# A change to a kernel

A Trainium2 kernel in Tile for eight cores. Each change is traced through the code before it is run; then its result is given, and at the end why.

## The kernel

This version passes the check below. Parts that the changes do not touch are left out, as marked.

~~~python
import numpy as np
import ml_dtypes
import concourse.bass as bass
import concourse.tile as tile
from concourse import mybir
from concourse.kernels.custom_comms.mesh import tile_mesh_allgather_device
F32 = mybir.dt.float32
F32R = mybir.dt.float32r
F16 = mybir.dt.float16
BF = mybir.dt.bfloat16
ALU = mybir.AluOpType
ACTF = mybir.ActivationFunctionType
AX = mybir.AxisListType
NEG = -30000.0
GROUPS = [list(range(8))]
T, D, NB = 2048, 128, 16
E = 16
def input_shard_spec():
    return {}
def _tables():
    bf = ml_dtypes.bfloat16
    half = 4
# ... lines 23 to 37 left out
    tri01 = (k <= q).astype(np.float32)
# ... lines 39 to 45 left out
    return c(idf), c(csz), c(cb), c(mk.astype(bf))
def rev(ap):
    dims = [list(d) for d in ap.ap]
    st, n = dims[-1]
    dims[-1] = [-st, n]
    return bass.AP(ap.tensor, ap.offset + st * (n - 1), dims)
def bc(ap, shape):
    return ap.to_broadcast(list(shape))
def kernel(tc, ins, outs):
    nc = tc.nc
    V, S, G, PE, SP = nc.vector, nc.scalar, nc.gpsimd, nc.tensor, nc.sync
    out = outs[0]
    I = {k.replace("L0_", ""): v for k, v in ins.items()}
# ... lines 59 to 65 left out
    with es:
        cp = es.enter_context(tc.sbuf_pool(name="const", bufs=1))
        wk = es.enter_context(tc.sbuf_pool(name="work", bufs=2))
        one = es.enter_context(tc.sbuf_pool(name="one", bufs=1))
        pid = nc.partition_id()
        S.preload_act_table_set("natural_log_exp_and_others")
        msA = es.enter_context(ExitStack())
        msA.enter_context(tc.manual_schedule(engines={mybir.EngineType.SP, mybir.EngineType.DVE, mybir.EngineType.PE, mybir.EngineType.Activation, mybir.EngineType.Pool}))
        xsrc = I["attn_a_x"][0, :, :].rearrange("(b p) c -> p b c", p=128)
        offs = (pid, 15 - pid)
        xo = cp.tile([128, 2, 128], BF, name="xo")
        x_sb = cp.tile([128, NB, 128], BF, name="x_sb")
        cb = cp.tile([128, 384], BF, name="cb")
        Wraw = cp.tile([128, 212], BF, name="Wraw")
        bia = cp.tile([1, 356], BF, name="bia")
        csz = cp.tile([128, 24, 8], F32, name="csz")
        identf_t = cp.tile([128, 128], F32, name="identf")
        S.dma_start(out=cb[:], in_=cb_d[:, :])
        for i in range(4):
            SP.dma_start(out=x_sb[:, 4 * i:4 * i + 4, :], in_=xsrc[:, 4 * i:4 * i + 4, :])
        S.dma_start(out=Wraw[:, 20:148], in_=I["attn_a_Wq"][:, :])
        S.dma_start(out=Wraw[:, 0:8], in_=I["attn_a_Wk"][:, :])
        S.dma_start(out=Wraw[:, 12:20], in_=I["attn_a_Wv"][:, :])
        S.dma_start(out=csz[:], in_=csz_d[:, :, :])
        for nm, a, b in (("attn_a_bk", 0, 8), ("attn_a_bv", 12, 20), ("attn_a_bq", 20, 148),
                         ("attn_a_bo", 212, 340), ("ffn_gates", 340, 356)):
            G.dma_start(out=bia[:, a:b], in_=I[nm][:].unsqueeze(0))
        SP.dma_start(out=identf_t[:], in_=cf_d[:, :])
        for k in range(2):
            SP.dma_start(out=xo[:, k:k + 1, :], in_=xsrc[:, bass.ds(offs[k], 1), :])
        identf = identf_t[:]
        cenf = cp.tile([128, 128], F32, name="cenf")
        ident = cb[:, 0:128]
        cen = cb[:, 128:256]
        tri01 = cb[:, 256:384]
        Wo = cp.tile([128, 128], BF, name="Wo")
        sim = cp.tile([128, E], BF, name="sim")
        WU = cp.tile([128, 64, 4], BF, name="WU")
        WV = cp.tile([128, 256], BF, name="WV")
        WtF = cp.tile([128, 128], BF, name="WtF")
        W64 = cp.tile([64, 64 + 64 + 64 + 128], BF, name="W64")
        mask = cp.tile([128, 2, 8, 128], BF, name="mask")
        Wp = {}
        for nm in ("q", "k", "v", "o"):
            Wp[nm] = cp.tile([128, E, 128], BF, name="Wp_" + nm)
        eps = cp.tile([128, 4], F32, name="eps")
        ones_b = cp.tile([128, 128], BF, name="ones_b")
        ones_f = cp.tile([128, 128], F32, name="ones_f")
        QTOK = cp.tile([128, 16, 64], BF, name="QTOK")
        KZ = cp.tile([128, 24, 64], BF, name="KZ")
        VZ = cp.tile([128, 24, 34], F32R, name="VZ")
        KT = cp.tile([128, 18, 128], BF, name="KT")
        QT = cp.tile([128, 2048], BF, name="QT")
# ... lines 119 to 127 left out
        G.tensor_copy(out=VZ[:, 0:8, 16:17], in_=bc(ones_f[:, 0:1].unsqueeze(1), (128, 8, 1)))
        G.tensor_copy(out=VZ[:, 8:24, 33:34], in_=bc(ones_f[:, 0:1].unsqueeze(1), (128, 16, 1)))
        G.memset(KT[64:128], 0.0)
        G.memset(QT[64:128], 0.0)
        wq3 = Wraw[:, 20:148].rearrange("p (h d) -> p h d", d=8)
        wr3 = Wraw[:, 148:212].rearrange("p (h d) -> p h d", d=4)
        psA = es.enter_context(ExitStack())
        pS = psA.enter_context(tc.psum_pool(name="pS", bufs=2))
        pO = psA.enter_context(tc.psum_pool(name="pO", bufs=1))
        xT = cp.tile([128, NB, 128], BF, name="xT")
        st = cp.tile([128, NB, 6], F32, name="st")
        Wc_ps = pS.tile([128, 1024], F32, name="Wc_ps", tag="S")
        Wc = cp.tile([128, 212], BF, name="Wc")
        Wl = cp.tile([128, 212], BF, name="Wl")
        for i in range(4):
            xT_ps = pO.tile([128, 1024], BF, name="xT_ps%d" % i, tag="o%d" % i)
            for j in range(4):
                PE.transpose(xT_ps[:, j * 128:(j + 1) * 128], x_sb[:, 4 * i + j, :], ident)
            if i == 3:
                PE.matmul(Wc_ps[:, 0:212], lhsT=cen, rhs=Wraw[:], start=True, stop=True)
            S.copy(out=xT[:, 4 * i:4 * i + 4, :], in_=xT_ps[:, 0:512].rearrange("p (b c) -> p b c", c=128))
            for j in range(4):
                V.bn_stats(out=st[:, 4 * i + j, :], in_=x_sb[:, 4 * i + j, :])
            if i == 2:
                for dst, src in ((Wraw[:, 8:10], Wraw[:, 2:4]), (Wraw[:, 10:12], Wraw[:, 0:2]),
                                 (wr3[:, :, 0:2], wq3[:, :, 2:4]), (wr3[:, :, 2:4], wq3[:, :, 0:2])):
                    V.tensor_copy(out=dst, in_=src)
        S.copy(out=Wc[:], in_=Wc_ps[:, 0:212])
        bq3 = bia[:, 20:148].rearrange("p (h d) -> p h d", d=8)
        br3 = bia[:, 148:212].rearrange("p (h d) -> p h d", d=4)
        for dst, src in ((bia[:, 8:10], bia[:, 2:4]), (bia[:, 10:12], bia[:, 0:2]),
                         (br3[:, :, 0:2], bq3[:, :, 2:4]), (br3[:, :, 2:4], bq3[:, :, 0:2])):
            G.tensor_copy(out=dst, in_=src)
        d1 = cp.tile([128, NB], F32, name="d1")
        d2 = cp.tile([128, NB], F32, name="d2")
        rz = cp.tile([128, 24], F32, name="rz")
        V.tensor_tensor(out=d1[:], in0=st[:, :, 1], in1=st[:, :, 4], op=ALU.subtract)
        V.tensor_tensor(out=d2[:], in0=st[:, :, 2], in1=st[:, :, 5], op=ALU.add)
        V.scalar_tensor_tensor(out=d1[:], in0=d1[:], scalar=32.0, in1=d1[:], op0=ALU.mult, op1=ALU.mult)
        V.tensor_tensor(out=d2[:], in0=d2[:], in1=d1[:], op=ALU.add)
        S.activation(out=d1[:], in_=d2[:], func=ACTF.Ln, scale=1.0 / 128.0, bias=eps[:, 0:1])
        S.activation(out=rz[:, 8:24], in_=d1[:], func=ACTF.Exp, scale=-0.5)
        S.activation(out=rz[:, 0:8], in_=rev(d1[:, 0:8]), func=ACTF.Exp, scale=-0.5)
        V.tensor_tensor(out=Wl[:], in0=Wc_ps[:, 0:212], in1=Wc[:], op=ALU.subtract)
        kv_ps = pS.tile([128, 1024], F32, name="kv_ps", tag="S")
        kv3 = kv_ps[:, 0:768].rearrange("p (b c) -> p b c", c=32)
        for z in list(range(8, 24)) + list(range(8)):
            b = 7 - z if z < 8 else z - 8
            PE.matmul(kv3[:, z, 0:20], lhsT=xT[:, b, :], rhs=Wc[:, 0:20], start=True, stop=False)
            PE.matmul(kv3[:, z, 0:20], lhsT=xT[:, b, :], rhs=Wl[:, 0:20], start=False, stop=True)
        bi_ps = pO.tile([128, 512], F32, name="bi_ps", tag="o0")
        PE.matmul(bi_ps[:, 0:356], lhsT=ones_b[0:1, :], rhs=bia[:], start=True, stop=True)
        bib = cp.tile([128, 356], F32, name="bib")
        S.copy(out=bib[:], in_=bi_ps[:, 0:356])
        xTo = cp.tile([128, 2, 128], BF, name="xTo")
        for k in range(2):
            V.tensor_copy(out=xTo[:, k:k + 1, :], in_=xT[:, bass.ds(offs[k], 1), :])
        q_ps = pO.tile([128, 512], F32, name="q_ps", tag="o1")
# ... lines 186 to 188 left out
        warm = pO.tile([128, 512], F32, name="warm", tag="o2")
        def warm_up(n):
            for _ in range(n):
                PE.matmul(warm[:], lhsT=ident, rhs=x_sb[:, 0:4, :].rearrange("p a b -> p (a b)"), start=True, stop=True)
        warm_up(5)
        kv = cp.tile([128, 24, 12], F32, name="kv")
        vz = cp.tile([128, 24, 8], F32, name="vz")
        S.copy(out=vz[:], in_=kv3[:, :, 12:20])
        V.tensor_tensor(out=kv[:], in0=kv3[:, :, 0:12], in1=bc(rz[:].unsqueeze(2), (128, 24, 12)), op=ALU.mult)
        V.tensor_tensor(out=kv[:], in0=kv[:], in1=bc(bib[:, 0:12].unsqueeze(1), (128, 24, 12)), op=ALU.add)
        G.tensor_tensor(out=vz[:], in0=vz[:], in1=bc(rz[:].unsqueeze(2), (128, 24, 8)), op=ALU.mult)
        G.tensor_tensor(out=vz[:], in0=vz[:], in1=bc(bib[:, 12:20].unsqueeze(1), (128, 24, 8)), op=ALU.add)
# ... lines 201 to 203 left out
        Vw = cp.tile([128, 17, 34], F32R, name="Vw")
        kr = cp.tile([128, 24, 2, 4], F32, name="kr")
        V.tensor_tensor(out=kr[:, :, 0, :], in0=kv[:, :, 0:4], in1=csz[:, :, 0:4], op=ALU.mult)
        V.tensor_tensor(out=kr[:, :, 1, :], in0=kv[:, :, 8:12], in1=csz[:, :, 4:8], op=ALU.mult)
        V.tensor_tensor(out=kv[:, :, 0:4], in0=kr[:, :, 0, :], in1=kr[:, :, 1, :], op=ALU.add)
# ... lines 209 to 213 left out
        Kw = cp.tile([128, 18, 64], BF, name="Kw")
        G.memset(Kw[:, 17:18, :], 0.0)
        V.tensor_copy(out=Kw[:, 0:17, :], in_=KZ[:, bass.ds(7 - pid, 17), :])
        kt_ps = pS.tile([128, 2048], BF, name="kt_ps", tag="S")
        kt3 = kt_ps[:].rearrange("p (g c) -> p g c", c=128)
        KT4 = KT[:].rearrange("p (g i) c -> p g i c", i=2)
        for g in range(9):
            PE.transpose(kt3[:, g, :], Kw[:, 2 * g:2 * g + 2, :].rearrange("p a b -> p (a b)"), ident)
        S.copy(out=KT4[0:64, :, 0, :], in_=kt3[0:64, 0:9, :])
        S.copy(out=KT4[0:64, :, 1, :], in_=kt3[64:128, 0:9, :])
        rso = cp.tile([128, 2], F32, name="rso")
        cso = cp.tile([128, 2, 8], F32, name="cso")
# ... lines 226 to 228 left out
        qn = cp.tile([128, 2, 192], F32, name="qn")
# ... lines 230 to 234 left out
        qt = cp.tile([128, 2, 2, 16, 4], F32, name="qt")
        V.tensor_tensor(out=qt[:, 0], in0=q0[:, :, :, 0:4], in1=bc(cso[:, :, 0:4].unsqueeze(2), (128, 2, 16, 4)), op=ALU.mult)
        V.tensor_tensor(out=qt[:, 1], in0=qr0, in1=bc(cso[:, :, 4:8].unsqueeze(2), (128, 2, 16, 4)), op=ALU.mult)
        V.tensor_tensor(out=q0[:, :, :, 0:4], in0=qt[:, 0], in1=qt[:, 1], op=ALU.add)
        for k in range(2):
# ... lines 240 to 242 left out
            V.tensor_tensor(out=QTOK[:, :, c + 8:c + 16], in0=q0[:, k], in1=QTOK[:, :, c:c + 8], op=ALU.subtract)
        G.tensor_copy(out=Vw[:], in_=VZ[:, bass.ds(7 - pid, 17), :])
        warm_up(5)
        QT4 = QT[:].rearrange("p (g i c) -> p g i c", i=2, c=128)
        for hf in range(2):
            qt_ps = pO.tile([128, 1024], BF, name="qt_ps%d" % hf, tag="o%d" % (3 * hf))
            qt3 = qt_ps[:].rearrange("p (g c) -> p g c", c=128)
            gs = slice(4 * hf, 4 * hf + 4)
            for g in range(4):
                PE.transpose(qt3[:, g, :], QTOK[:, 2 * (4 * hf + g):2 * (4 * hf + g) + 2, :].rearrange("p a b -> p (a b)"), ident)
            V.tensor_copy(out=QT4[0:64, gs, 0, :], in_=qt3[0:64, 0:4, :])
            S.copy(out=QT4[0:64, gs, 1, :], in_=qt3[64:128, 0:4, :])
        SP.dma_start(out=sim[:], in_=I["ffn_sim_matrix"][:, :])
        SP.dma_start(out=WU[:], in_=I["attn_b_W_U"][:, :, :])
        SP.dma_start(out=WV[:], in_=bc(I["attn_b_W_V"][:, :].flatten().unsqueeze(0), (128, 256)))
        SP.dma_start(out=WtF[:, 0:64], in_=I["attn_b_W_toP"][:, :])
        SP.dma_start(out=WtF[:, 64:128], in_=I["attn_b_W_F"][:, :])
# ... lines 260 to 264 left out
        for nm in ("k", "v", "q", "o"):
# ... lines 266 to 268 left out
        O_t = [pO.tile([128, 512], F32, name="O%d" % c, tag="o%d" % c) for c in range(4)]
        order = [1, 2, 0, 3, 4, 5, 16] + list(range(6, 16))
        def av(P, s, cp_, first, last):
            for j in range(2):
                PE.matmul(O_t[2 * cp_ + j][0:34, :], lhsT=Vw[:, s, :], rhs=P[:, j * 512:(j + 1) * 512], start=first, stop=last)
        pend = []
        navs = [0, 0]
        def flush(n):
            while len(pend) > n:
                P, s, cp_ = pend.pop(0)
                navs[cp_] += 1
                av(P, s, cp_, navs[cp_] == 1, navs[cp_] == 17)
        sg = cp.tile([128, E], F32, name="sg")
        simf = cp.tile([128, E], F32, name="simf")
        sim2 = cp.tile([128, E], F32, name="sim2")
        simn = cp.tile([128, E], F32, name="simn")
        simc = cp.tile([128, E], F32, name="simc")
        Y = cp.tile([128, 64, 4], F32, name="Y")
        Weff = cp.tile([128, 64], F32, name="Weff")
        W64f = cp.tile([64, 320], F32, name="W64f")
        WuF = cp.tile([128, 128], F32, name="WuF")
        Wtf = cp.tile([128, 128], F32, name="Wtf")
        WCF = cp.tile([64, 128], F32, name="WCF")
        Wof = cp.tile([128, 128], F32, name="Wof")
        xob = cp.tile([128, 2, 128], F32, name="xob")
        identh_t = cp.tile([128, 128], F16, name="identh")
        identh = identh_t[:]
        big = cp.tile([128, 2, 8], F32, name="big")
        G.memset(big[:], 3.0e38)
        zz = cp.tile([64, 128], F32, name="zz")
        G.memset(zz[:], 0.0)
        G.tensor_scalar(out=cenf[:], in0=identf, scalar1=-1.0 / 128.0, scalar2=None, op0=ALU.add)
        for s in order:
            for cp_ in range(2):
                s_ps = pS.tile([128, 1024], F32, name="s_ps", tag="S")
                for j in range(2):
                    c = 2 * cp_ + j
                    PE.matmul(s_ps[:, j * 512:(j + 1) * 512], lhsT=KT[:, s, :],
                              rhs=QT[:, c * 512:(c + 1) * 512], start=True, stop=True)
                P = wk.tile([128, 1024], F32R, name="P", bufs=6)
                S.activation(out=P[:], in_=s_ps[:], func=ACTF.Exp, scale=scA)
                if s in (0, 16):
                    V.tensor_tensor(out=P[:].rearrange("p (a b) -> p a b", b=128), in0=P[:].bitcast(F32).rearrange("p (a b) -> p a b", b=128),
                                    in1=bc(tri01.unsqueeze(1), (128, 8, 128)), op=ALU.mult)
                pend.append((P, s, cp_))
                flush(3)
            if s == 4:
                S.activation(out=sg[:], in_=bib[:, 340:356], func=ACTF.Exp, scale=-1.0)
                V.tensor_scalar(out=sg[:], in0=sg[:], scalar1=1.0, scalar2=None, op0=ALU.add)
                V.reciprocal(out=sg[:], in_=sg[:])
                V.tensor_copy(out=simf[:], in_=sim[:])
                V.tensor_tensor(out=sim2[:], in0=simf[:], in1=simf[:], op=ALU.mult)
# ... lines 321 to 325 left out
                V.tensor_copy(out=Wof[:], in_=Wo[:])
                V.tensor_tensor(out=xob[:], in0=xo[:], in1=bc(bib[:, 212:340].unsqueeze(1), (128, 2, 128)), op=ALU.add)
                V.tensor_copy(out=identh, in_=ident)
        flush(0)
        oS = cp.tile([34, 2048], F32, name="oS")
        for c in range(4):
            (S.copy if c % 2 else V.tensor_copy)(out=oS[:, c * 512:(c + 1) * 512], in_=O_t[c][0:34, :])
        ot_ps = pS.tile([128, 1024], F32, name="ot_ps", tag="S")
        ot3 = ot_ps[:].rearrange("p (h c) -> p h c", c=64)
        for h in range(16):
            PE.transpose(ot3[:, h, 0:34], oS[:, h * 128:(h + 1) * 128], identf[0:34, 0:34])
        ot4 = ot3[:, :, 0:34].rearrange("p h (k c) -> p h k c", k=2)
        rl = cp.tile([128, 16, 2], F32, name="rl")
        lA = cp.tile([128, 16, 2], F32, name="lA")
        oN = cp.tile([128, 2, 16, 8], F32, name="oN")
        oLo = cp.tile([128, 2, 16, 8], F32, name="oLo")
        for k in range(2):
            S.copy(out=oLo[:, k], in_=ot3[:, :, 17 * k + 8:17 * k + 16])
        V.reciprocal(out=rl[:], in_=ot4[:, :, :, 16])
        oT_ps = pO.tile([128, 512], F32, name="oT_ps", tag="o0")
        oT = cp.tile([128, 256], F32, name="oT")
        for k in range(2):
            V.tensor_tensor(out=oN[:, k], in0=ot3[:, :, 17 * k:17 * k + 8], in1=oLo[:, k], op=ALU.add)
            V.tensor_tensor(out=oN[:, k], in0=oN[:, k], in1=bc(rl[:, :, k:k + 1], (128, 16, 8)), op=ALU.mult)
            PE.transpose(oT_ps[:, k * 128:(k + 1) * 128], oN[:, k].rearrange("p a b -> p (a b)"), identf)
            S.copy(out=oT[:, k * 128:(k + 1) * 128], in_=oT_ps[:, k * 128:(k + 1) * 128])
        S.copy(out=lA[:], in_=ot4[:, :, :, 16])
        pr_ps = pO.tile([128, 512], F32, name="pr_ps", tag="o1")
        x1 = cp.tile([128, 2, 128], F32, name="x1")
        for k in range(2):
            sl_ = slice(k * 128, (k + 1) * 128)
            PE.matmul(pr_ps[:, sl_], lhsT=oT[:, sl_], rhs=Wof[:], start=True, stop=True)
            V.tensor_tensor(out=x1[:, k, :], in0=pr_ps[:, sl_], in1=xob[:, k, :], op=ALU.add)
        ss_ps = pO.tile([128, 512], F32, name="ss_ps", tag="o2")
        PE.matmul(ss_ps[:, 0:E], lhsT=ones_f[:], rhs=sim2[:], start=True, stop=True)
        S.activation(out=sim2[:], in_=ss_ps[:, 0:E], func=ACTF.Ln, bias=eps[:, 1:2])
        S.activation(out=sim2[:], in_=sim2[:], func=ACTF.Exp, scale=-0.5)
        G.tensor_tensor(out=simn[:], in0=simf[:], in1=sim2[:], op=ALU.mult)
        PE.matmul(ss_ps[:, 64:64 + E], lhsT=cenf[:], rhs=simn[:], start=True, stop=True)
        S.copy(out=simc[:], in_=ss_ps[:, 64:64 + E])
        wt_ps = pO.tile([128, 512], F32, name="wt_ps", tag="o3")
        PE.transpose(wt_ps[0:64, 0:128], Weff[:], identf)
        PE.transpose(wt_ps[0:64, 128:192], W64f[:, 128:192], identf[0:64, 0:64])
        WT = cp.tile([64, 192], F32, name="WT")
        S.copy(out=WT[:], in_=wt_ps[0:64, 0:192])
        wf_ps = pO.tile([128, 512], F32, name="wf_ps", tag="o0")
        PE.matmul(wf_ps[:, 0:64], lhsT=WT[:, 0:128], rhs=W64f[:, 64:128], start=True, stop=True)
        PE.matmul(wf_ps[:, 64:192], lhsT=WT[:, 0:128], rhs=W64f[:, 192:320], start=True, stop=True)
        PE.matmul(wf_ps[0:64, 192:320], lhsT=WT[:, 128:192], rhs=W64f[:, 192:320], start=True, stop=True)
        S.copy(out=WuF[:, 0:64], in_=wf_ps[:, 0:64])
        S.copy(out=Wtf[:], in_=wf_ps[:, 64:192])
        S.copy(out=WCF[:], in_=wf_ps[0:64, 192:320])
        msA.close()
        psA.close()
        ENG = {mybir.EngineType.DVE, mybir.EngineType.PE, mybir.EngineType.Activation}
        def stats(xin, l2):
            s6 = wk.tile([128, 2, 6], F32, name="s6")
            mv = wk.tile([128, 2, 2], F32, name="mv")
            for k in range(2):
                V.bn_stats(out=s6[:, k, :], in_=xin[:, k, :])
            for k in range(2):
                V.bn_aggr(out=mv[:, k, :], in_=s6[:, k, :])
            lnv = wk.tile([128, 2], F32, name="lnv")
            rs = wk.tile([128, 2], F32, name="rs")
            riv = None
            if l2:
                lnw = wk.tile([128, 2], F32, name="lnw")
                riv = wk.tile([128, 2], F32, name="riv")
                S.activation(out=lnw[:], in_=mv[:, :, 1], func=ACTF.Ln, scale=128.0, bias=eps[:, 2:3])
                S.activation(out=riv[:], in_=lnw[:], func=ACTF.Exp, scale=-0.5)
            S.activation(out=lnv[:], in_=mv[:, :, 1], func=ACTF.Ln, bias=eps[:, 0:1])
            S.activation(out=rs[:], in_=lnv[:], func=ACTF.Exp, scale=-0.5)
            nm = wk.tile([128, 2], F32, name="nm")
            V.scalar_tensor_tensor(out=nm[:], in0=mv[:, :, 0], scalar=-1.0, in1=rs[:], op0=ALU.mult, op1=ALU.mult)
            return rs, riv, nm
        def ffn(xin, xout, L, M, li):
            st_ = ExitStack()
            with st_:
                st_.enter_context(tc.manual_schedule(engines=ENG))
                pp = st_.enter_context(tc.psum_pool(name="ffn_ps%d" % li, bufs=1))
                xr_ps = pp.tile([128, 512], F32, name="xr_ps", tag="b0")
                xrT = wk.tile([128, 256], F32, name="xrT")
                lg_ps = pp.tile([128, 512], F32, name="lg_ps", tag="b1")
                for k in range(2):
                    sl = slice(k * 128, (k + 1) * 128)
                    PE.transpose(xr_ps[:, sl], xin[:, k, :], identf)
                    S.copy(out=xrT[:, sl], in_=xr_ps[:, sl])
                    PE.matmul(lg_ps[:, k * 16:(k + 1) * 16], lhsT=xrT[:, sl], rhs=simc[:], start=True, stop=True)
                rs, riv, nm = stats(xin, True)
                lg = wk.tile([128, 2, 16], F32, name="lg")
                for k in range(2):
                    V.scalar_tensor_tensor(out=lg[:, k, :], in0=lg_ps[:, k * 16:(k + 1) * 16], scalar=riv[:, k:k + 1], in1=sg[:],
                                           op0=ALU.mult, op1=ALU.subtract)
                m8 = wk.tile([128, 2, 8], F32, name="m8")
                for k in range(2):
                    V.max(out=m8[:, k, :], in_=lg[:, k, :])
                npm = wk.tile([128, 2], F32, name="npm")
                V.tensor_scalar(out=npm[:], in0=m8[:, :, 0], scalar1=0.0, scalar2=-1.0, op0=ALU.max, op1=ALU.mult)
                V.tensor_copy(out=big[:, :, 0:2], in_=m8[:, :, 0:2])
                ex = wk.tile([128, 2, 16], F32, name="ex")
                for k in range(2):
                    S.activation(out=ex[:, k, :], in_=lg[:, k, :], func=ACTF.Exp, bias=npm[:, k:k + 1])
                ia = wk.tile([128, 2], F32, name="ia")
                V.tensor_scalar(out=ia[:], in0=m8[:, :, 0], scalar1=0.0, scalar2=None, op0=ALU.is_le)
                rep = wk.tile([128, 2, 16], F32, name="rep")
                for k in range(2):
                    V.match_replace(out=rep[:, k, :], in_to_replace=big[:, k, :], in_values=lg[:, k, :], imm_value=-3.0e38)
                tm = wk.tile([128, 2, 16], F32, name="tm")
                V.tensor_tensor(out=tm[:], in0=rep[:], in1=lg[:], op=ALU.not_equal)
                pe_ = wk.tile([128, 2, 16], F32, name="pe_")
                V.scalar_tensor_tensor(out=pe_[:], in0=lg[:], scalar=0.0, in1=ex[:], op0=ALU.is_gt, op1=ALU.mult)
                val = wk.tile([128, 2, 16], F32, name="val")
                sm = wk.tile([128, 2], F32, name="sm")
# ... lines 439 to 442 left out
                rw = wk.tile([128, 2, 16], BF, name="rw")
                V.tensor_tensor(out=rw[:], in0=val[:], in1=bc(sm[:].unsqueeze(2), (128, 2, 16)), op=ALU.mult)
                rt_ps = pp.tile([128, 1024], BF, name="rt_ps", tag="b2")
                for k in range(2):
                    PE.transpose(rt_ps[0:16, k * 128:(k + 1) * 128], rw[:, k, :], ident)
                rwT = wk.tile([16, 256], BF, name="rwT")
                V.tensor_copy(out=rwT[:], in_=rt_ps[0:16, 0:256])
                xn = wk.tile([128, 2, 128], F16, name="xn")
                xt_ps = pp.tile([128, 1024], F16, name="xt_ps", tag="b0")
                xtb = wk.tile([128, 256], F16, name="xtb")
                for k in range(2):
                    S.activation(out=xn[:, k, :], in_=xin[:, k, :], func=ACTF.Identity, scale=rs[:, k:k + 1], bias=nm[:, k:k + 1])
                for k in range(2):
                    PE.transpose(xt_ps[:, k * 128:(k + 1) * 128], xn[:, k, :], identh)
                S.copy(out=xtb[:], in_=xt_ps[:, 0:256])
                RW = wk.tile([128, E, 256], F16, name="RW", bufs=1)
                xs = wk.tile([128, E, 256], F16, name="xs", bufs=1)
                k_ps = pp.tile([128, 512], F32, name="k_ps", tag="b1")
                v_ps = pp.tile([128, 512], F32, name="v_ps", tag="b2")
                q_ps = pp.tile([128, 512], F32, name="q_ps", tag="b0")
                kst = wk.tile([128, 256], F16, name="kst")
                vst = wk.tile([128, 2, 128], F16, name="vst")
                qst = wk.tile([128, 256], F16, name="qst")
                Kall = wk.tile([128, 8, 256], F16, name="Kall", bufs=1)
                Vall = wk.tile([128, 8, 2, 128], F16, name="Vall", bufs=1)
                def spread(g):
                    rb = pp.tile([128, 512], F32, name="rb", tag="rb", bufs=4)
                    for j in range(2):
                        PE.matmul(rb[:, j * 256:(j + 1) * 256], lhsT=bc(ident[0:16, 2 * g + j:2 * g + j + 1], (16, 128)), rhs=rwT[:],
                                  start=True, stop=True)
                    gs = slice(2 * g, 2 * g + 2)
                    (V.tensor_copy if g in (2, 6) else S.copy)(out=RW[:, gs, :], in_=rb[:].rearrange("p (a b) -> p a b", b=256))
                    V.tensor_tensor(out=xs[:, gs, :], in0=RW[:, gs, :], in1=bc(xtb[:].unsqueeze(1), (128, 2, 256)), op=ALU.mult)
# ... lines 476 to 494 left out
            with st_:
                st_.enter_context(tc.manual_schedule(engines=ENG))
                pp = st_.enter_context(tc.psum_pool(name="ffa_ps%d" % li, bufs=1))
                PA = wk.tile([128, 8, 256], BF, name="PA", bufs=1)
                PB = wk.tile([128, 8, 128], BF, name="PB", bufs=1)
                scF = float(1.0 / np.sqrt(128.0))
                o_ps = pp.tile([128, 512], F32, name="o_ps", tag="o")
                l_ps = pp.tile([128, 512], F32, name="l_ps", tag="l")
                for g in range(4):
                    sa = pp.tile([128, 512], F32, name="sa", tag="sa%d" % g)
                    sa3 = sa[:].rearrange("p (a b) -> p a b", b=256)
                    PE.matmul(sa3[:, :, 0:128], lhsT=ident, rhs=mask[:, 0, 2 * g:2 * g + 2, :], start=True, stop=False, skip_group_check=True)
                    for j in range(2):
                        R = 2 * g + j
                        PE.matmul(sa3[:, j, :], lhsT=Kall[:, R, 0:128], rhs=qst[:], start=False, stop=True, skip_group_check=True)
                    S.activation(out=PA[:, 2 * g:2 * g + 2, :], in_=sa3, func=ACTF.Exp, scale=scF)
                for g in range(2):
                    sb = pp.tile([128, 512], F32, name="sb", tag="sb%d" % g)
                    sb3 = sb[:].rearrange("p (a b) -> p a b", b=128)
                    PE.matmul(sb3, lhsT=ident, rhs=mask[:, 1, 4 * g:4 * g + 4, :], start=True, stop=False, skip_group_check=True)
                    for j in range(4):
                        R = 4 * g + j
# ... lines 517 to 525 left out
                aoT = wk.tile([128, 256], BF, name="aoT")
# ... lines 527 to 532 left out
                as_ = wk.tile([128, E, 256], BF, name="as_", bufs=1)
                y_ps = [pp.tile([128, 512], F32, name="y_ps%d" % k, tag="sa%d" % k) for k in range(2)]
                rlf = wk.tile([128, 2], F32, name="rlf")
# ... lines 536 to 548 left out
        x2 = cp.tile([128, 2, 128], F32, name="x2")
        L1 = cp.tile([128, 2], F32, name="L1")
        L2 = cp.tile([128, 2], F32, name="L2")
        M1 = cp.tile([128, 3], F32, name="M1")
        M2 = cp.tile([128, 3], F32, name="M2")
        ffn(x1, x2, L1, M1, 1)
        x3 = cp.tile([128, 2, 128], F32, name="x3")
        st_ = ExitStack()
        with st_:
# ... lines 558 to 560 left out
            xn = wk.tile([128, 2, 128], F32, name="xnb")
            xt_ps = pp.tile([128, 512], F32, name="xts_ps", tag="a")
            xt = wk.tile([128, 256], F32, name="xts")
            F_ps = pp.tile([128, 512], F32, name="F_ps", tag="F")
            u_ps = pp.tile([128, 512], F32, name="u_ps", tag="u")
# ... lines 566 to 575 left out
            h_ps = pp.tile([128, 512], F32, name="h_ps", tag="h")
            def sigm(out, z, nm_):
                t = wk.tile([64, 256], F32, name=nm_)
                S.activation(out=t[:], in_=z, func=ACTF.Exp, scale=-1.0)
                S.activation(out=t[:], in_=t[:], func=ACTF.Ln, bias=eps[0:64, 3:4])
                S.activation(out=out, in_=t[:], func=ACTF.Exp, scale=-1.0)
            Fg = wk.tile([64, 256], F32, name="Fg")
            sigm(Fg[:], F_ps[0:64, 0:256], "f1")
            z_ps = pp.tile([128, 512], F32, name="z_ps", tag="F")
# ... lines 585 to 587 left out
            lam = wk.tile([64, 256], F32, name="lam")
            sigm(lam[:], z_ps[0:64, 0:256], "f2")
            PS = wk.tile([64, 2, 256], F32, name="PS")
            ends = wk.tile([64, 2, 2], F32, name="ends")
# ... lines 592 to 600 left out
            eall = wk.tile([64, 8, 4], F32, name="eall")
            tile_mesh_allgather_device(tc, eall[:], ends[:].rearrange("p a b -> p (a b)"), "R p f -> S p R f", replica_groups=GROUPS, stream="k")
            pz = wk.tile([64, 2, 16], F32, name="pz")
# ... lines 604 to 606 left out
            car = wk.tile([64, 17], F32, name="car")
            V.memset(car[:, 0:1], 0.0)
            V.tensor_tensor_scan(out=car[:, 1:17], data0=pz[:, 0, :], data1=pz[:, 1, :], initial=0.0, op0=ALU.mult, op1=ALU.add)
            co = wk.tile([64, 2], F32, name="co")
            V.tensor_copy(out=co[:, 0:1], in_=car[:, bass.ds(pid, 1)])
            V.tensor_copy(out=co[:, 1:2], in_=car[:, bass.ds(15 - pid, 1)])
            cb2 = wk.tile([64, 256], F32, name="cb2")
# ... lines 614 to 619 left out
        x4 = cp.tile([128, 2, 128], BF, name="x4")
        ffn(x3, x4, L2, M2, 2)
        fin = cp.tile([128, 8, 2, 128], BF, name="fin")
# ... lines 623 to 629 left out
~~~

## The check

Each version is built for the chip and then run in the instruction-level simulator with its race detector on. The run must end, and the outputs must be finite and agree with the reference within bounds. A version can fail by a data race, a semaphore race, a deadlock, NaN or inf, wrong values, a read of memory that it has not written, or a refusal by the build. The simulator fills memory that was never written with NaN and refuses most reads of bytes that still belong to an earlier tile. Tile gives a tile its slot at its first write; tiles of one tag take their slots in the order in which the code first writes them, while other ready work may be reordered; a deadlock over slots is found when the kernel is built.

## Change 1, to the kernel above

~~~diff
--- before.py
+++ after.py
@@ -68,7 +68,6 @@
         wk = es.enter_context(tc.sbuf_pool(name="work", bufs=2))
         one = es.enter_context(tc.sbuf_pool(name="one", bufs=1))
         pid = nc.partition_id()
-        S.preload_act_table_set("natural_log_exp_and_others")
         msA = es.enter_context(ExitStack())
         msA.enter_context(tc.manual_schedule(engines={mybir.EngineType.SP, mybir.EngineType.DVE, mybir.EngineType.PE, mybir.EngineType.Activation, mybir.EngineType.Pool}))
         xsrc = I["attn_a_x"][0, :, :].rearrange("(b p) c -> p b c", p=128)
@@ -86,9 +85,11 @@
         S.dma_start(out=Wraw[:, 20:148], in_=I["attn_a_Wq"][:, :])
         S.dma_start(out=Wraw[:, 0:8], in_=I["attn_a_Wk"][:, :])
         S.dma_start(out=Wraw[:, 12:20], in_=I["attn_a_Wv"][:, :])
+        for nm, a, b in (("attn_a_bk", 0, 8), ("attn_a_bv", 12, 20), ("attn_a_bq", 20, 148)):
+            S.dma_start(out=bia[:, a:b], in_=I[nm][:].unsqueeze(0))
         S.dma_start(out=csz[:], in_=csz_d[:, :, :])
-        for nm, a, b in (("attn_a_bk", 0, 8), ("attn_a_bv", 12, 20), ("attn_a_bq", 20, 148),
-                         ("attn_a_bo", 212, 340), ("ffn_gates", 340, 356)):
+        S.preload_act_table_set("natural_log_exp_and_others")
+        for nm, a, b in (("attn_a_bo", 212, 340), ("ffn_gates", 340, 356)):
             G.dma_start(out=bia[:, a:b], in_=I[nm][:].unsqueeze(0))
         SP.dma_start(out=identf_t[:], in_=cf_d[:, :])
         for k in range(2):
@@ -108,6 +109,12 @@
         Wp = {}
         for nm in ("q", "k", "v", "o"):
             Wp[nm] = cp.tile([128, E, 128], BF, name="Wp_" + nm)
+        def warmer(pool, tag="warm"):
+            w = pool.tile([128, 512], F32, name="warm", tag=tag)
+            def run(n):
+                for _ in range(n):
+                    PE.matmul(w[:], lhsT=ident, rhs=x_sb[:, 0:4, :].rearrange("p a b -> p (a b)"), start=True, stop=True)
+            return run
         eps = cp.tile([128, 4], F32, name="eps")
         ones_b = cp.tile([128, 128], BF, name="ones_b")
         ones_f = cp.tile([128, 128], F32, name="ones_f")
@@ -132,13 +139,16 @@
         wq3 = Wraw[:, 20:148].rearrange("p (h d) -> p h d", d=8)
         wr3 = Wraw[:, 148:212].rearrange("p (h d) -> p h d", d=4)
         psA = es.enter_context(ExitStack())
-        pS = psA.enter_context(tc.psum_pool(name="pS", bufs=2))
+        pS = psA.enter_context(tc.psum_pool(name="pS", bufs=3))
         pO = psA.enter_context(tc.psum_pool(name="pO", bufs=1))
         xT = cp.tile([128, NB, 128], BF, name="xT")
         st = cp.tile([128, NB, 6], F32, name="st")
-        Wc_ps = pS.tile([128, 1024], F32, name="Wc_ps", tag="S")
+        Wc_ps = pS.tile([128, 512], F32, name="Wc_ps", tag="S")
         Wc = cp.tile([128, 212], BF, name="Wc")
         Wl = cp.tile([128, 212], BF, name="Wl")
+        for dst, src in ((Wraw[:, 8:10], Wraw[:, 2:4]), (Wraw[:, 10:12], Wraw[:, 0:2]),
+                         (wr3[:, :, 0:2], wq3[:, :, 2:4]), (wr3[:, :, 2:4], wq3[:, :, 0:2])):
+            G.tensor_copy(out=dst, in_=src)
         for i in range(4):
             xT_ps = pO.tile([128, 1024], BF, name="xT_ps%d" % i, tag="o%d" % i)
             for j in range(4):
@@ -148,10 +158,6 @@
             S.copy(out=xT[:, 4 * i:4 * i + 4, :], in_=xT_ps[:, 0:512].rearrange("p (b c) -> p b c", c=128))
             for j in range(4):
                 V.bn_stats(out=st[:, 4 * i + j, :], in_=x_sb[:, 4 * i + j, :])
-            if i == 2:
-                for dst, src in ((Wraw[:, 8:10], Wraw[:, 2:4]), (Wraw[:, 10:12], Wraw[:, 0:2]),
-                                 (wr3[:, :, 0:2], wq3[:, :, 2:4]), (wr3[:, :, 2:4], wq3[:, :, 0:2])):
-                    V.tensor_copy(out=dst, in_=src)
         S.copy(out=Wc[:], in_=Wc_ps[:, 0:212])
         bq3 = bia[:, 20:148].rearrange("p (h d) -> p h d", d=8)
         br3 = bia[:, 148:212].rearrange("p (h d) -> p h d", d=4)
@@ -169,16 +175,16 @@
         S.activation(out=rz[:, 8:24], in_=d1[:], func=ACTF.Exp, scale=-0.5)
         S.activation(out=rz[:, 0:8], in_=rev(d1[:, 0:8]), func=ACTF.Exp, scale=-0.5)
         V.tensor_tensor(out=Wl[:], in0=Wc_ps[:, 0:212], in1=Wc[:], op=ALU.subtract)
-        kv_ps = pS.tile([128, 1024], F32, name="kv_ps", tag="S")
-        kv3 = kv_ps[:, 0:768].rearrange("p (b c) -> p b c", c=32)
+        kv_ps = pS.tile([128, 512], F32, name="kv_ps", tag="S")
+        kv3 = kv_ps[:, 0:480].rearrange("p (b c) -> p b c", c=20)
         for z in list(range(8, 24)) + list(range(8)):
             b = 7 - z if z < 8 else z - 8
             PE.matmul(kv3[:, z, 0:20], lhsT=xT[:, b, :], rhs=Wc[:, 0:20], start=True, stop=False)
             PE.matmul(kv3[:, z, 0:20], lhsT=xT[:, b, :], rhs=Wl[:, 0:20], start=False, stop=True)
         bi_ps = pO.tile([128, 512], F32, name="bi_ps", tag="o0")
-        PE.matmul(bi_ps[:, 0:356], lhsT=ones_b[0:1, :], rhs=bia[:], start=True, stop=True)
+        PE.matmul(bi_ps[:, 0:212], lhsT=ones_b[0:1, :], rhs=bia[:, 0:212], start=True, stop=True)
         bib = cp.tile([128, 356], F32, name="bib")
-        S.copy(out=bib[:], in_=bi_ps[:, 0:356])
+        S.copy(out=bib[:, 0:212], in_=bi_ps[:, 0:212])
         xTo = cp.tile([128, 2, 128], BF, name="xTo")
         for k in range(2):
             V.tensor_copy(out=xTo[:, k:k + 1, :], in_=xT[:, bass.ds(offs[k], 1), :])
@@ -186,10 +192,7 @@
         for k in range(2):
             PE.matmul(q_ps[:, k * 192:(k + 1) * 192], lhsT=xTo[:, k, :], rhs=Wc[:, 20:212], start=True, stop=False)
             PE.matmul(q_ps[:, k * 192:(k + 1) * 192], lhsT=xTo[:, k, :], rhs=Wl[:, 20:212], start=False, stop=True)
-        warm = pO.tile([128, 512], F32, name="warm", tag="o2")
-        def warm_up(n):
-            for _ in range(n):
-                PE.matmul(warm[:], lhsT=ident, rhs=x_sb[:, 0:4, :].rearrange("p a b -> p (a b)"), start=True, stop=True)
+        warm_up = warmer(pO, "o2")
         warm_up(5)
         kv = cp.tile([128, 24, 12], F32, name="kv")
         vz = cp.tile([128, 24, 8], F32, name="vz")
@@ -214,13 +217,14 @@
         Kw = cp.tile([128, 18, 64], BF, name="Kw")
         G.memset(Kw[:, 17:18, :], 0.0)
         V.tensor_copy(out=Kw[:, 0:17, :], in_=KZ[:, bass.ds(7 - pid, 17), :])
-        kt_ps = pS.tile([128, 2048], BF, name="kt_ps", tag="S")
+        kt_ps = pS.tile([128, 1024], BF, name="kt_ps", tag="S")
+        kt9_ps = pO.tile([128, 1024], BF, name="kt9_ps", tag="m")
         kt3 = kt_ps[:].rearrange("p (g c) -> p g c", c=128)
-        KT4 = KT[:].rearrange("p (g i) c -> p g i c", i=2)
         for g in range(9):
-            PE.transpose(kt3[:, g, :], Kw[:, 2 * g:2 * g + 2, :].rearrange("p a b -> p (a b)"), ident)
-        S.copy(out=KT4[0:64, :, 0, :], in_=kt3[0:64, 0:9, :])
-        S.copy(out=KT4[0:64, :, 1, :], in_=kt3[64:128, 0:9, :])
+            PE.transpose(kt3[:, g, :] if g < 8 else kt9_ps[:, 0:128], Kw[:, 2 * g:2 * g + 2, :].rearrange("p a b -> p (a b)"), ident)
+        for i in range(2):
+            S.copy(out=KT[0:64, 9 * i:9 * i + 8, :], in_=kt3[64 * i:64 * i + 64, :, :])
+        S.copy(out=KT[0:64, 8, :], in_=kt9_ps[0:64, 0:128])
         rso = cp.tile([128, 2], F32, name="rso")
         cso = cp.tile([128, 2, 8], F32, name="cso")
         for k in range(2):
@@ -243,15 +247,14 @@
             V.tensor_tensor(out=QTOK[:, :, c + 8:c + 16], in0=q0[:, k], in1=QTOK[:, :, c:c + 8], op=ALU.subtract)
         G.tensor_copy(out=Vw[:], in_=VZ[:, bass.ds(7 - pid, 17), :])
         warm_up(5)
-        QT4 = QT[:].rearrange("p (g i c) -> p g i c", i=2, c=128)
+        QT3 = QT[:].rearrange("p (n c) -> p n c", c=128)
         for hf in range(2):
             qt_ps = pO.tile([128, 1024], BF, name="qt_ps%d" % hf, tag="o%d" % (3 * hf))
             qt3 = qt_ps[:].rearrange("p (g c) -> p g c", c=128)
-            gs = slice(4 * hf, 4 * hf + 4)
             for g in range(4):
                 PE.transpose(qt3[:, g, :], QTOK[:, 2 * (4 * hf + g):2 * (4 * hf + g) + 2, :].rearrange("p a b -> p (a b)"), ident)
-            V.tensor_copy(out=QT4[0:64, gs, 0, :], in_=qt3[0:64, 0:4, :])
-            S.copy(out=QT4[0:64, gs, 1, :], in_=qt3[64:128, 0:4, :])
+            V.tensor_copy(out=QT3[0:64, 4 * hf:4 * hf + 4, :], in_=qt3[0:64, 0:4, :])
+            S.copy(out=QT3[0:64, 8 + 4 * hf:8 + 4 * hf + 4, :], in_=qt3[64:128, 0:4, :])
         SP.dma_start(out=sim[:], in_=I["ffn_sim_matrix"][:, :])
         SP.dma_start(out=WU[:], in_=I["attn_b_W_U"][:, :, :])
         SP.dma_start(out=WV[:], in_=bc(I["attn_b_W_V"][:, :].flatten().unsqueeze(0), (128, 256)))
@@ -268,16 +271,13 @@
         scA = float(1.0 / np.sqrt(np.float32(8.0)))
         O_t = [pO.tile([128, 512], F32, name="O%d" % c, tag="o%d" % c) for c in range(4)]
         order = [1, 2, 0, 3, 4, 5, 16] + list(range(6, 16))
-        def av(P, s, cp_, first, last):
-            for j in range(2):
-                PE.matmul(O_t[2 * cp_ + j][0:34, :], lhsT=Vw[:, s, :], rhs=P[:, j * 512:(j + 1) * 512], start=first, stop=last)
         pend = []
-        navs = [0, 0]
+        navs = [0] * 4
         def flush(n):
             while len(pend) > n:
-                P, s, cp_ = pend.pop(0)
-                navs[cp_] += 1
-                av(P, s, cp_, navs[cp_] == 1, navs[cp_] == 17)
+                P, sl_, c = pend.pop(0)
+                navs[c] += 1
+                PE.matmul(O_t[c][0:34, :], lhsT=Vw[:, sl_, :], rhs=P[:], start=navs[c] == 1, stop=navs[c] == 17)
         sg = cp.tile([128, E], F32, name="sg")
         simf = cp.tile([128, E], F32, name="simf")
         sim2 = cp.tile([128, E], F32, name="sim2")
@@ -295,24 +295,26 @@
         identh = identh_t[:]
         big = cp.tile([128, 2, 8], F32, name="big")
         G.memset(big[:], 3.0e38)
+        rwT = cp.tile([128, 256], BF, name="rwT")
+        G.memset(rwT[:], 0.0)
         zz = cp.tile([64, 128], F32, name="zz")
         G.memset(zz[:], 0.0)
         G.tensor_scalar(out=cenf[:], in0=identf, scalar1=-1.0 / 128.0, scalar2=None, op0=ALU.add)
         for s in order:
-            for cp_ in range(2):
-                s_ps = pS.tile([128, 1024], F32, name="s_ps", tag="S")
-                for j in range(2):
-                    c = 2 * cp_ + j
-                    PE.matmul(s_ps[:, j * 512:(j + 1) * 512], lhsT=KT[:, s, :],
-                              rhs=QT[:, c * 512:(c + 1) * 512], start=True, stop=True)
-                P = wk.tile([128, 1024], F32R, name="P", bufs=6)
+            for c in range(4):
+                s_ps = pS.tile([128, 512], F32, name="s_ps", tag="S")
+                PE.matmul(s_ps[:], lhsT=KT[:, (s % 2) * 9 + s // 2, :], rhs=QT[:, c * 512:(c + 1) * 512], start=True, stop=True)
+                P = wk.tile([128, 512], F32R, name="P", bufs=10)
                 S.activation(out=P[:], in_=s_ps[:], func=ACTF.Exp, scale=scA)
                 if s in (0, 16):
                     V.tensor_tensor(out=P[:].rearrange("p (a b) -> p a b", b=128), in0=P[:].bitcast(F32).rearrange("p (a b) -> p a b", b=128),
-                                    in1=bc(tri01.unsqueeze(1), (128, 8, 128)), op=ALU.mult)
-                pend.append((P, s, cp_))
-                flush(3)
+                                    in1=bc(tri01.unsqueeze(1), (128, 4, 128)), op=ALU.mult)
+                pend.append((P, s, c))
+                flush(6)
             if s == 4:
+                bo_ps = pO.tile([128, 512], F32, name="bo_ps", tag="m")
+                PE.matmul(bo_ps[:, 0:144], lhsT=ones_b[0:1, :], rhs=bia[:, 212:356], start=True, stop=True)
+                V.tensor_copy(out=bib[:, 212:356], in_=bo_ps[:, 0:144])
                 S.activation(out=sg[:], in_=bib[:, 340:356], func=ACTF.Exp, scale=-1.0)
                 V.tensor_scalar(out=sg[:], in0=sg[:], scalar1=1.0, scalar2=None, op0=ALU.add)
                 V.reciprocal(out=sg[:], in_=sg[:])
@@ -326,55 +328,61 @@
                 V.tensor_copy(out=Wof[:], in_=Wo[:])
                 V.tensor_tensor(out=xob[:], in0=xo[:], in1=bc(bib[:, 212:340].unsqueeze(1), (128, 2, 128)), op=ALU.add)
                 V.tensor_copy(out=identh, in_=ident)
+            if s == 7:
+                ss_ps = pO.tile([128, 512], F32, name="ss_ps", tag="m")
+                PE.matmul(ss_ps[:, 0:E], lhsT=ones_f[:], rhs=sim2[:], start=True, stop=True)
+                S.activation(out=sim2[:], in_=ss_ps[:, 0:E], func=ACTF.Ln, bias=eps[:, 1:2])
+                S.activation(out=sim2[:], in_=sim2[:], func=ACTF.Exp, scale=-0.5)
+                G.tensor_tensor(out=simn[:], in0=simf[:], in1=sim2[:], op=ALU.mult)
+            if s == 8:
+                PE.matmul(ss_ps[:, 64:64 + E], lhsT=cenf[:], rhs=simn[:], start=True, stop=True)
+                V.tensor_copy(out=simc[:], in_=ss_ps[:, 64:64 + E])
+                wt_ps = pO.tile([128, 512], F32, name="wt_ps", tag="m")
+                PE.transpose(wt_ps[0:64, 0:128], Weff[:], identf)
+                PE.transpose(wt_ps[0:64, 128:192], W64f[:, 128:192], identf[0:64, 0:64])
+                WT = cp.tile([64, 192], F32, name="WT")
+                V.tensor_copy(out=WT[:], in_=wt_ps[0:64, 0:192])
+            if s == 9:
+                wf_ps = pO.tile([128, 512], F32, name="wf_ps", tag="m")
+                PE.matmul(wf_ps[:, 0:64], lhsT=WT[:, 0:128], rhs=W64f[:, 64:128], start=True, stop=True)
+                PE.matmul(wf_ps[:, 64:192], lhsT=WT[:, 0:128], rhs=W64f[:, 192:320], start=True, stop=True)
+                PE.matmul(wf_ps[0:64, 192:320], lhsT=WT[:, 128:192], rhs=W64f[:, 192:320], start=True, stop=True)
+                V.tensor_copy(out=WuF[:, 0:64], in_=wf_ps[:, 0:64])
+                V.tensor_copy(out=Wtf[:], in_=wf_ps[:, 64:192])
+                V.tensor_copy(out=WCF[:], in_=wf_ps[0:64, 192:320])
         flush(0)
         oS = cp.tile([34, 2048], F32, name="oS")
         for c in range(4):
             (S.copy if c % 2 else V.tensor_copy)(out=oS[:, c * 512:(c + 1) * 512], in_=O_t[c][0:34, :])
-        ot_ps = pS.tile([128, 1024], F32, name="ot_ps", tag="S")
-        ot3 = ot_ps[:].rearrange("p (h c) -> p h c", c=64)
-        for h in range(16):
-            PE.transpose(ot3[:, h, 0:34], oS[:, h * 128:(h + 1) * 128], identf[0:34, 0:34])
-        ot4 = ot3[:, :, 0:34].rearrange("p h (k c) -> p h k c", k=2)
+        lA = cp.tile([128, 16, 2], F32, name="lA")
         rl = cp.tile([128, 16, 2], F32, name="rl")
-        lA = cp.tile([128, 16, 2], F32, name="lA")
+        oM = cp.tile([128, 16, 2, 16], F32, name="oM")
         oN = cp.tile([128, 2, 16, 8], F32, name="oN")
-        oLo = cp.tile([128, 2, 16, 8], F32, name="oLo")
-        for k in range(2):
-            S.copy(out=oLo[:, k], in_=ot3[:, :, 17 * k + 8:17 * k + 16])
-        V.reciprocal(out=rl[:], in_=ot4[:, :, :, 16])
-        oT_ps = pO.tile([128, 512], F32, name="oT_ps", tag="o0")
         oT = cp.tile([128, 256], F32, name="oT")
-        for k in range(2):
-            V.tensor_tensor(out=oN[:, k], in0=ot3[:, :, 17 * k:17 * k + 8], in1=oLo[:, k], op=ALU.add)
-            V.tensor_tensor(out=oN[:, k], in0=oN[:, k], in1=bc(rl[:, :, k:k + 1], (128, 16, 8)), op=ALU.mult)
+        for i in range(2):
+            ot_ps = pS.tile([128, 512], F32, name="ot_ps", tag="S")
+            ot3 = ot_ps[:].rearrange("p (h c) -> p h c", c=64)
+            for g in range(8):
+                PE.transpose(ot3[:, g, 0:34], oS[:, (8 * i + g) * 128:(8 * i + g + 1) * 128], identf[0:34, 0:34])
+            ot4 = ot3[:, :, 0:34].rearrange("p h (k c) -> p h k c", k=2)
+            hs = slice(8 * i, 8 * i + 8)
+            V.tensor_copy(out=lA[:, hs], in_=ot4[:, :, :, 16])
+            V.reciprocal(out=rl[:, hs], in_=lA[:, hs])
+            V.tensor_tensor(out=oM[:, hs], in0=ot4[:, :, :, 0:16], in1=bc(rl[:, hs].unsqueeze(3), (128, 8, 2, 16)), op=ALU.mult)
+        oT_ps = pS.tile([128, 512], F32, name="oT_ps", tag="S")
+        oM5 = oM[:].rearrange("p (i g) k c -> p i g k c", i=2)
+        oN5 = oN[:].rearrange("p k (g i) d -> p k g i d", i=2)
+        for k in range(2):
+            for i in range(2):
+                V.tensor_tensor(out=oN5[:, k, :, i], in0=oM5[:, i, :, k, 0:8], in1=oM5[:, i, :, k, 8:16], op=ALU.add)
             PE.transpose(oT_ps[:, k * 128:(k + 1) * 128], oN[:, k].rearrange("p a b -> p (a b)"), identf)
             S.copy(out=oT[:, k * 128:(k + 1) * 128], in_=oT_ps[:, k * 128:(k + 1) * 128])
-        S.copy(out=lA[:], in_=ot4[:, :, :, 16])
-        pr_ps = pO.tile([128, 512], F32, name="pr_ps", tag="o1")
+        pr_ps = pS.tile([128, 512], F32, name="pr_ps", tag="S")
         x1 = cp.tile([128, 2, 128], F32, name="x1")
         for k in range(2):
             sl_ = slice(k * 128, (k + 1) * 128)
             PE.matmul(pr_ps[:, sl_], lhsT=oT[:, sl_], rhs=Wof[:], start=True, stop=True)
             V.tensor_tensor(out=x1[:, k, :], in0=pr_ps[:, sl_], in1=xob[:, k, :], op=ALU.add)
-        ss_ps = pO.tile([128, 512], F32, name="ss_ps", tag="o2")
-        PE.matmul(ss_ps[:, 0:E], lhsT=ones_f[:], rhs=sim2[:], start=True, stop=True)
-        S.activation(out=sim2[:], in_=ss_ps[:, 0:E], func=ACTF.Ln, bias=eps[:, 1:2])
-        S.activation(out=sim2[:], in_=sim2[:], func=ACTF.Exp, scale=-0.5)
-        G.tensor_tensor(out=simn[:], in0=simf[:], in1=sim2[:], op=ALU.mult)
-        PE.matmul(ss_ps[:, 64:64 + E], lhsT=cenf[:], rhs=simn[:], start=True, stop=True)
-        S.copy(out=simc[:], in_=ss_ps[:, 64:64 + E])
-        wt_ps = pO.tile([128, 512], F32, name="wt_ps", tag="o3")
-        PE.transpose(wt_ps[0:64, 0:128], Weff[:], identf)
-        PE.transpose(wt_ps[0:64, 128:192], W64f[:, 128:192], identf[0:64, 0:64])
-        WT = cp.tile([64, 192], F32, name="WT")
-        S.copy(out=WT[:], in_=wt_ps[0:64, 0:192])
-        wf_ps = pO.tile([128, 512], F32, name="wf_ps", tag="o0")
-        PE.matmul(wf_ps[:, 0:64], lhsT=WT[:, 0:128], rhs=W64f[:, 64:128], start=True, stop=True)
-        PE.matmul(wf_ps[:, 64:192], lhsT=WT[:, 0:128], rhs=W64f[:, 192:320], start=True, stop=True)
-        PE.matmul(wf_ps[0:64, 192:320], lhsT=WT[:, 128:192], rhs=W64f[:, 192:320], start=True, stop=True)
-        S.copy(out=WuF[:, 0:64], in_=wf_ps[:, 0:64])
-        S.copy(out=Wtf[:], in_=wf_ps[:, 64:192])
-        S.copy(out=WCF[:], in_=wf_ps[0:64, 192:320])
         msA.close()
         psA.close()
         ENG = {mybir.EngineType.DVE, mybir.EngineType.PE, mybir.EngineType.Activation}
@@ -403,6 +411,7 @@
             with st_:
                 st_.enter_context(tc.manual_schedule(engines=ENG))
                 pp = st_.enter_context(tc.psum_pool(name="ffn_ps%d" % li, bufs=1))
+                warm_up = warmer(pp)
                 xr_ps = pp.tile([128, 512], F32, name="xr_ps", tag="b0")
                 xrT = wk.tile([128, 256], F32, name="xrT")
                 lg_ps = pp.tile([128, 512], F32, name="lg_ps", tag="b1")
@@ -410,7 +419,9 @@
                     sl = slice(k * 128, (k + 1) * 128)
                     PE.transpose(xr_ps[:, sl], xin[:, k, :], identf)
                     S.copy(out=xrT[:, sl], in_=xr_ps[:, sl])
-                    PE.matmul(lg_ps[:, k * 16:(k + 1) * 16], lhsT=xrT[:, sl], rhs=simc[:], start=True, stop=True)
+                for k in range(2):
+                    PE.matmul(lg_ps[:, k * 16:(k + 1) * 16], lhsT=xrT[:, k * 128:(k + 1) * 128], rhs=simc[:], start=True, stop=True)
+                warm_up(9)
                 rs, riv, nm = stats(xin, True)
                 lg = wk.tile([128, 2, 16], F32, name="lg")
                 for k in range(2):
@@ -445,13 +456,12 @@
                 rt_ps = pp.tile([128, 1024], BF, name="rt_ps", tag="b2")
                 for k in range(2):
                     PE.transpose(rt_ps[0:16, k * 128:(k + 1) * 128], rw[:, k, :], ident)
-                rwT = wk.tile([16, 256], BF, name="rwT")
-                V.tensor_copy(out=rwT[:], in_=rt_ps[0:16, 0:256])
+                V.tensor_copy(out=rwT[0:16, :], in_=rt_ps[0:16, 0:256])
                 xn = wk.tile([128, 2, 128], F16, name="xn")
                 xt_ps = pp.tile([128, 1024], F16, name="xt_ps", tag="b0")
                 xtb = wk.tile([128, 256], F16, name="xtb")
-                for k in range(2):
-                    S.activation(out=xn[:, k, :], in_=xin[:, k, :], func=ACTF.Identity, scale=rs[:, k:k + 1], bias=nm[:, k:k + 1])
+                S.activation(out=xn[:, 0, :], in_=xin[:, 0, :], func=ACTF.Identity, scale=rs[:, 0:1], bias=nm[:, 0:1])
+                G.tensor_scalar(out=xn[:, 1, :], in0=xin[:, 1, :], scalar1=rs[:, 1:2], scalar2=nm[:, 1:2], op0=ALU.mult, op1=ALU.add)
                 for k in range(2):
                     PE.transpose(xt_ps[:, k * 128:(k + 1) * 128], xn[:, k, :], identh)
                 S.copy(out=xtb[:], in_=xt_ps[:, 0:256])
@@ -468,7 +478,7 @@
                 def spread(g):
                     rb = pp.tile([128, 512], F32, name="rb", tag="rb", bufs=4)
                     for j in range(2):
-                        PE.matmul(rb[:, j * 256:(j + 1) * 256], lhsT=bc(ident[0:16, 2 * g + j:2 * g + j + 1], (16, 128)), rhs=rwT[:],
+                        PE.matmul(rb[:, j * 256:(j + 1) * 256], lhsT=bc(ident[:, 2 * g + j:2 * g + j + 1], (128, 128)), rhs=rwT[:],
                                   start=True, stop=True)
                     gs = slice(2 * g, 2 * g + 2)
                     (V.tensor_copy if g in (2, 6) else S.copy)(out=RW[:, gs, :], in_=rb[:].rearrange("p (a b) -> p a b", b=256))
~~~

### Trace

1. Hunks, in the diff's order.
- `S.preload_act_table_set` moves after the ACT DMA issues, inside the manual schedule.
- Three loads into `bia[0:8]`, `bia[12:20]` and `bia[20:148]` move from the G queue to the S queue. Two loads stay on G.
- `warmer(pool, tag)` replaces the old warm-up function.
- `pS` goes from 2 to 3 buffers of half the size; `Wc_ps`, `kv_ps`, `kt_ps` and `s_ps` shrink to 2 KiB.
- The rotated columns of `Wraw` are copied by G, before the transpose loop.
- `kv3` becomes 24 x 20, packed.
- The bias matmul is split: columns 0:212 early, 212:356 at `s == 4`.
- `kt9_ps` is added under a new tag `m`; `KT` and `QT` become parity-grouped.
- The score loop runs per 512 columns, with 10 P buffers and `flush(6)`.
- Weight products move into the loop at s = 7, 8 and 9, on tag `m`.
- The attention tail uses two `ot_ps` tiles, `oM` and `oN5`.
- ffn gets a warm bank, a full-height `rwT`, half of `xn` on G, and a 128-row spread.

2. PSUM banks. `pS`: 3 slots x 2048 B = 3 banks. `pO`: o0, o1, o2, o3 and m = 5 banks. The sum is 8, and the partition has 8. `kt_ps` is 1024 x 2 B = 2048 B, one bank; `kt9_ps` is the same size. In ffn: b0, b1, b2, four rb and warm = 8. The middle of ffn (before the second `with st_`) is partly left out, so another tag there cannot be excluded; the printed tags fit exactly.

3. Accumulation in `kv3`. Group z covers columns 20z to 20z+19; z = 23 ends at 480, inside 512. Each z issues `start=True`, then `stop=True`, before the next z starts. The Trainium skill (PSUM) states that a starting matmul clears the bank's written bits and not its data, so a later start leaves finished sums alone. Order z = 8, ..., 23, 0, ..., 7 opens one group at a time. The readers `kv3[:, :, 0:12]` and `12:20` match the width of 20.

4. `Wraw`. Are columns 8:12 and 148:212 written before the `Wc_ps` matmul? The four G copies come after the Wq and Wk DMAs in code and before the `i == 3` matmul; 0:8, 12:20 and 20:148 come from DMA. All 212 columns have a writer, and Tile orders the G reads after the DMAs. Source and destination share partitions.

5. `bia` and `bib`. The first matmul reads `bia[:, 0:212]`: DMA gives 0:8, 12:20, 20:148; G copies give 8:12 and 148:212. At `s == 4` the second reads 212:356, from the two G loads. `bib[:, 212:356]` is written by V before `sg` reads 340:356 and `xob` reads 212:340 in the same block. Earlier printed readers stop at column 20; the q bias lines are left out.

6. Could S refuse the bias loads? HWDGE cannot cast. `Wraw`, a BF tile, is already loaded from `attn_a_Wq` by S, and `x_sb` by SP, so those inputs arrive as BF. The dtype of the three biases themselves is not printed; nothing printed sets them apart from the weights. This remains a small uncertainty.

7. `KT` indices. For g = 0..7 the lower half of a transpose is block 2g and the upper half is 2g+1. The copies write `KT[0:64, 0:8]` (even) and `KT[0:64, 9:17]` (odd); `kt9_ps[0:64]` gives index 8, block 16. The reader uses `(s % 2) * 9 + s // 2`: s = 1 gives 9, s = 2 gives 1, s = 16 gives 8, s = 15 gives 16. Index 17 has no lower-half write, and no s reaches it. Rows 64:128 come from the G memset.

8. `QT` order. hf = 0 writes even heads to column blocks 0..3 and odd heads to 8..11; hf = 1 writes 4..7 and 12..15. So block 8i+g holds head 2g+i. `tri01` is broadcast over blocks, four per 512 columns, so permuting heads leaves the mask right.

9. Score loop. First trip s = 1, c = 0: scores go to an S slot, ACT writes P0, pend = 1. At the seventh append `flush(6)` pops P0 with c = 0 into `O_t[0]`, `navs[0] = 1`, start. Live P tiles reach 7, within 10 slots. The fourth `s_ps` waits for ACT to finish reading the first, and ACT needs only an earlier PE matmul. A middle trip, s = 16: V multiplies P by `tri01`, and the consuming matmul is six pushes later. At the end `flush(0)` pops six; each c has 17 pops, so stop falls at the seventeenth. `Vw[:, sl_, :]` still uses unpermuted s, which agrees with the key block.

10. Tag `m` with one buffer: kt9, bo, ss, wt, wf, in code order. The s order visits 4, 5, 16, 6, 7, 8, 9. Does PE wait on something behind it? At s = 8 PE writes `ss_ps[:, 64:80]` after `simn`; V copies `simc`; then the `wt_ps` transposes need that V copy. V needs only the earlier PE matmul. At s = 9 `wf_ps` waits for V's `WT` copy, which the matmul needs anyway. No cycle appears.

11. Sources of those products. `sim2` is set by V at s = 4. `Weff` and `W64f` are created after the earlier omitted blocks, so their writers must lie in the omitted lines inside `s == 4`, before s = 8 in trace order. `cenf` is written by G before the loop. The later names keep shapes: `WT` 64 x 192, `WuF[:, 0:64]`, `Wtf`, `WCF`.

12. Attention tail. For i = 0 the transposes read oS blocks 0..7 (heads 0, 2, ..., 14); for i = 1, blocks 8..15. Each has 34 columns split as k = 2 by 17; column 16 is the denominator. `oM[:, hs]` is 8 x 2 x 16 with one PSUM input. `oN5[:, k, :, i]` puts (g, i) at head 2g+i: i = 1, g = 3 is oM row 11 and head 7. The sum of 0:8 and 8:16 after scaling equals the former scaling after the sum, up to rounding. `lA` now follows the permuted order; a reader of it may sit in the omitted final lines, and none is printed.

13. Slots in the tail: ot0, ot1, oT and pr rotate over three S slots. `pr_ps` reuses a slot whose readers on V feed `oN`, already ahead of it.

14. ffn. `rwT` rows 16:128 are zeroed by G; V rewrites rows 0:16 in each call. The spread's lhsT is column 2g+j of `ident` over 128 rows, which selects row 2g+j; at g = 7, j = 1 that is row 15. Zero rows multiply zeros, so no NaN enters. G's `tensor_scalar` reads SBUF only, with F32 [P,1] scalars `rs` and `nm`, and computes x*rs+nm as the ACT half does; Tile orders it before the transpose. `warm` reads the persistent `x_sb` and `ident`, and nothing reads it. Should its nine matmuls delay anything, only time changes.

15. Space: P falls from 24 KiB to 20 KiB; `oM` adds 2 KiB; `oLo` goes. Growth is negative.

16. Weighing. No certain fault was found. The riskiest new access is the permuted `KT`/`QT` layout, closed by `oN5 = oN[:].rearrange("p k (g i) d -> p k g i d", i=2)` together with the index `(s % 2) * 9 + s // 2`. What remains open is the bias dtype on S and an omitted ffn tag. The forecast is a pass.

Verdict before the run: it passes the check (chance of passing: 84 in 100).

### Result

The version passed the check.

## Why change 1 passed

A near version read memory that it had not written, or went out of bounds:

~~~text
concourse.bass_interp.WorkerFailure: Worker process crashed during simulation: 1 (exit code 1), 2 (exit code 1), 3 (exit code 1), 6 (exit code 1), 7 (exit code 1), 8 (exit code 1)
Worker 1 raised RuntimeError: Attempt to read data for sbuf tensor Wraw_115 (id: 9) accessed memory that's partially uninitialized
(The other workers' errors are in this exception's `raised`, and on stderr.)
~~~

From that version to this one:

~~~diff
--- before.py
+++ after.py
@@ -147,4 +147,7 @@
         Wc = cp.tile([128, 212], BF, name="Wc")
         Wl = cp.tile([128, 212], BF, name="Wl")
+        for dst, src in ((Wraw[:, 8:10], Wraw[:, 2:4]), (Wraw[:, 10:12], Wraw[:, 0:2]),
+                         (wr3[:, :, 0:2], wq3[:, :, 2:4]), (wr3[:, :, 2:4], wq3[:, :, 0:2])):
+            G.tensor_copy(out=dst, in_=src)
         for i in range(4):
             xT_ps = pO.tile([128, 1024], BF, name="xT_ps%d" % i, tag="o%d" % i)
@@ -156,7 +159,4 @@
             for j in range(4):
                 V.bn_stats(out=st[:, 4 * i + j, :], in_=x_sb[:, 4 * i + j, :])
-        for dst, src in ((Wraw[:, 8:10], Wraw[:, 2:4]), (Wraw[:, 10:12], Wraw[:, 0:2]),
-                         (wr3[:, :, 0:2], wq3[:, :, 2:4]), (wr3[:, :, 2:4], wq3[:, :, 0:2])):
-            G.tensor_copy(out=dst, in_=src)
         S.copy(out=Wc[:], in_=Wc_ps[:, 0:212])
         bq3 = bia[:, 20:148].rearrange("p (h d) -> p h d", d=8)
~~~

The riskiest edit moves the rotated-column copies of `Wraw` from V, at `i == 2`, to G. The full-width read is `PE.matmul(Wc_ps[:, 0:212], lhsT=cen, rhs=Wraw[:], start=True, stop=True)`, issued inside the transpose loop at `i == 3`. The DMAs fill only columns 0:8, 12:20 and 20:148. Columns 8:12 and 148:212 have no printed writer but the four `G.tensor_copy(out=dst, in_=src)` lines.

In the near version those copies stood after the `for i in range(4)` loop, so in code order the matmul read `Wraw[:]` first. Tile derives a dependency from the accesses already traced, so a write traced later cannot feed an earlier read; it is only held behind that read. The simulator reported that `Wraw_115` is "partially uninitialized", which fits exactly those columns. The message names the tensor, not the reading instruction, but between the two places of the copies the matmul is the only instruction that reads `Wraw`.

In this version the copies stand before the loop, so the matmul is ordered after them and all 212 columns are written. The rule comes from the message and the order of the code. What stale bytes would do on a chip was not run.

The trace in hindsight. The forecast was right. Step 4 decided it: it lists all 212 columns and places the G copies before the `i == 3` matmul.

One phrase to recount, in step 9: "the consuming matmul is six pushes later". At s = 16 the matmul for a tile is issued when `len(pend)` exceeds 6, in the flush right after the sixth later push, so the count itself holds. Recounted: 8 banks in step 2, 480 columns in step 3, 17 pops per chunk in step 9, and P at 24 to 20 KiB in step 15 all hold. One phrase is false: step 12 says of readers of `lA` that "none is printed", but the new line `V.reciprocal(out=rl[:, hs], in_=lA[:, hs])` reads it. That line takes the same permuted rows, so the forecast does not change.

Steps 2, 11 and 12 leaned on left-out lines; step 6 left the bias dtype open. The pass settles those for the simulator.

To carry over. When copies that fill part of a tile move to another engine or place, check that they still stand in the code before the first instruction that reads the whole tile.
